# Zero fill of the unused rows of the adapter operand moved from the vector engine to GpSimd, with its own semaphore

A Trainium2 kernel in raw Bass, reviewed for correctness before it was run.

## The reference

~~~python
import numpy as np
import jax
import jax.numpy as jnp
def _softmax(x, axis=-1):
    return jax.nn.softmax(x, axis=axis)
def _gelu(x):
    return jax.nn.gelu(x, approximate=True)
def _silu(x):
    return jax.nn.silu(x)
def _sigmoid(x):
    return jax.nn.sigmoid(x)
def _layernorm(x, axis=-1, eps=1e-05):
    m = jnp.mean(x, axis=axis, keepdims=True)
    v = jnp.var(x, axis=axis, keepdims=True)
    return (x - m) / jnp.sqrt(v + eps)
def _scatter_add(tgt, idx, src, axis=0):
    return tgt.at[idx].add(src)
def _segment_sum(src, seg, n):
    return jax.ops.segment_sum(src, seg, n)
kernel_name = 'mk_cond_resid_d2_seqx_r4_0cd306'
def setup_inputs(seed: int=0):
    np.random.seed(seed)
    _w = jnp.asarray
    def _rec_inputs():
        import jax
        import jax.numpy as jnp
        _rk = jax.random.key(seed)
        x = -0.000125 + 0.9999 * jax.random.normal(jax.random.fold_in(_rk, 1), (128, 64, 512), jnp.float32)
        _lenS = 64 - jax.random.randint(jax.random.fold_in(_rk, 7), (128,), 0, max(1, 64 // 4) + 1, jnp.int32)
        _lenS2 = 64 - jax.random.randint(jax.random.fold_in(_rk, 8), (128,), 0, max(1, 64 // 4) + 1, jnp.int32)
        itok_B_0_7 = jax.random.randint(jax.random.fold_in(_rk, 11), (128,), 0, 8, jnp.int32)
        fside_8xS_0 = -0.00162727 + 0.0609077 * jax.random.normal(jax.random.fold_in(_rk, 12), (8, 64), jnp.float32)
        itok_B_0_6 = jax.random.randint(jax.random.fold_in(_rk, 13), (128,), 0, 7, jnp.int32)
        return (x, itok_B_0_7, fside_8xS_0, itok_B_0_6)
    x, itok_B_0_7, fside_8xS_0, itok_B_0_6 = _rec_inputs()
    def _L0_cond_setup():
        import jax, jax.numpy as jnp
        import numpy as np
        B, C, T = (64, 64, 512)
        D, N = (64, 8)
        key = jax.random.key(seed)
        k_x, k_s, k_w, k_b = jax.random.split(key, 4)
        scale = 1.0 / np.sqrt(C)
        x = jax.random.normal(k_x, (B, C, T), dtype=jnp.float32)
        subjects = jax.random.randint(k_s, (B,), 0, N, dtype=jnp.int64)
        weights = jax.random.normal(k_w, (N, C, D), dtype=jnp.float32) * scale
        bias = jax.random.normal(k_b, (N, D), dtype=jnp.float32) * scale
        return {'x': x, 'subjects': subjects, 'weights': weights, 'bias': bias}
    _L0_cond_all = _L0_cond_setup()
    _L0_cond_in = {k: v for k, v in _L0_cond_all.items() if k in ('weights',)}
    del _L0_cond_all
    def _L1_cond_setup():
        import jax, jax.numpy as jnp
        import numpy as np
        B, T, D_IN, D_OUT = (16, 512, 512, 512)
        N_ADAPTERS, RANK = (8, 16)
        key = jax.random.key(seed)
        k_x, k_w, k_a, k_b, k_s, k_idx = jax.random.split(key, 6)
        x = jax.random.normal(k_x, (B, T, D_IN), dtype=jnp.float32)
        W = jax.random.normal(k_w, (D_OUT, D_IN), dtype=jnp.float32) * (1.0 / np.sqrt(D_IN))
        A = jax.random.normal(k_a, (N_ADAPTERS, RANK, D_IN), dtype=jnp.float32) * 0.02
        Bm = jax.random.normal(k_b, (N_ADAPTERS, D_OUT, RANK), dtype=jnp.float32) * 0.02
        scalings = jnp.ones((N_ADAPTERS,), dtype=jnp.float32)
        adapter_idx = jax.random.randint(k_idx, (B,), 0, N_ADAPTERS, dtype=jnp.int32)
        return {'x': x, 'W': W, 'A': A, 'Bm': Bm, 'scalings': scalings, 'adapter_idx': adapter_idx}
    _L1_cond_all = _L1_cond_setup()
    _L1_cond_in = {k: v for k, v in _L1_cond_all.items() if k in ('W', 'A', 'Bm', 'scalings')}
    del _L1_cond_all
    return {'x': x, 'itok_B_0_7': itok_B_0_7, 'fside_8xS_0': fside_8xS_0, 'itok_B_0_6': itok_B_0_6, 'L0_cond_weights': _L0_cond_in['weights'], 'L1_cond_W': _L1_cond_in['W'], 'L1_cond_A': _L1_cond_in['A'], 'L1_cond_Bm': _L1_cond_in['Bm'], 'L1_cond_scalings': _L1_cond_in['scalings']}
def reference(x, itok_B_0_7, fside_8xS_0, itok_B_0_6, L0_cond_weights, L1_cond_W, L1_cond_A, L1_cond_Bm, L1_cond_scalings):
    import jax
    import jax.numpy as jnp
    def _L0_cond_ref(x, subjects, weights, bias):
        import jax, jax.numpy as jnp
        import numpy as np
        B, C, T = (64, 64, 512)
        D, N = (64, 8)
        w = weights[subjects]
        b = bias[subjects]
        out = jnp.einsum('bct,bcd->bdt', x, w)
        out = out + b[:, :, None]
        return out
    def _L1_cond_ref(x, W, A, Bm, scalings, adapter_idx):
        import jax, jax.numpy as jnp
        import numpy as np
        B, T, D_IN, D_OUT = (16, 512, 512, 512)
        N_ADAPTERS, RANK = (8, 16)
        H = jnp.einsum('btd,od->bto', x, W)
        A_b = A[adapter_idx]
        B_b = Bm[adapter_idx]
        s_b = scalings[adapter_idx]
        xa = jnp.einsum('btd,brd->btr', x, A_b)
        delta = jnp.einsum('btr,bor->bto', xa, B_b)
        delta = jax.lax.stop_gradient(delta * s_b[:, None, None])
        return H + delta
    x = x + _L0_cond_ref(x, itok_B_0_7, L0_cond_weights, fside_8xS_0)
    x = x + _L1_cond_ref(x, L1_cond_W, L1_cond_A, L1_cond_Bm, L1_cond_scalings, itok_B_0_6)
    return x
_drawn_inputs = setup_inputs
def setup_inputs(seed=0):
    import zlib
    import numpy as np
    out = dict(_drawn_inputs(seed))
    spreads = {'L1_cond_scalings': (1.0, 0.2)}
    factors = {}
    for name, (base, spread) in spreads.items():
        noise = np.random.default_rng([zlib.crc32(name.encode()), seed]).standard_normal(out[name].shape)
        drawn = base * np.exp(spread * noise) if base else spread * noise
        out[name] = jnp.asarray(drawn.astype(out[name].dtype))
    for name, factor in factors.items():
        out[name] = (out[name] * factor).astype(out[name].dtype)
    return out
~~~

## The kernel before

This version passed the check below.

Parts that the change does not touch are left out, as marked.

~~~python
from contextlib import ExitStack
import concourse.bass as bass
from concourse import mybir
F32 = mybir.dt.float32
F32R = mybir.dt.float32r
BF16 = mybir.dt.bfloat16
I32 = mybir.dt.int32
ALU = mybir.AluOpType
ACT = mybir.ActivationFunctionType
AX_X = mybir.AxisListType.X
ds = bass.ds
def cond_residual_layers(nc, x, subject, bias, adapter, w, W, A, Bm, scal, out):
    B, C, T = x.shape
    S = w.shape[0]
    K, R, _ = A.shape
    P = 128
    TC = T // P
    G = 4
    GR = G * R
    assert 2 * C == P and T % P == 0 and T * 4 == 2048 and GR <= 64 and K == S == 8
    PAIRS = B // 2
    MIXED = K // 2
    XR = 4
    OR = 4
    PR = 8
    L0_QUAD = 4
    HELD = 4
    HEAD = 4
    BODY = 8
    BODIES = 6
    TAIL = HEAD + BODY * BODIES
    assert PAIRS == 64 and BODIES == K - 2 and TAIL % 4 == 0 and TAIL <= PAIRS - MIXED
    with ExitStack() as ctx:
        def sb(name, shape, dt=F32):
            return ctx.enter_context(nc.sbuf_tensor(name, shape, dt))
        def sem(name):
            return ctx.enter_context(nc.semaphore(name))
        m_hi = sb("m_hi", [P, K * TC * T], F32R)
        m_lo = sb("m_lo", [P, K * TC * T], F32R)
        b_parts = sb("b_parts", [P, T], F32R)
        a_f = sb("a_f", [GR, T])
        a_parts = sb("a_parts", [P, T], F32R)
        b_nat = sb("b_nat", [P, K, TC * R])
        b_dup = sb("b_dup", [P, TC, P // G, G])
        o_ring = sb("o_ring", [P, OR, T])
        w_nat = o_ring
        p_all = sb("p_all", [P, S, C])
        bias_all = sb("bias_all", [P, S, C])
        p_pair = sb("p_pair", [P, PR, C])
        bias_pair = sb("bias_pair", [P, PR, P])
        x1 = sb("x1", [P, 2, TC, P])
        x1_hi = sb("x1_hi", [P, HELD, TC, P], F32R)
        x1_lo = sb("x1_lo", [P, HELD, TC, P], F32R)
        m_f = sb("m_f", [P, 2, T])
        low = m_f
        ident = sb("ident", [P, P])
        before = sb("before", [P, P])
        ones = sb("ones", [P, P])
        before_b = sb("before_b", [P, P], BF16)
        ones_b = sb("ones_b", [P, P], BF16)
        ident_b = sb("ident_b", [P, P], BF16)
        scal_all = sb("scal_all", [P, K])
        scal_row = sb("scal_row", [1, K])
        neg = sb("neg", [P, 2])
        iota_i = sb("iota_i", [P, B], I32)
        iota = sb("iota", [P, B])
        pid_i = sb("pid_i", [P, 1], I32)
        bits_i = sb("bits_i", [P, 2], I32)
        ids_i = sb("ids_i", [P, 2], I32)
        vals = sb("vals", [P, 4], BF16)
        firsts = sb("firsts", [P, K], BF16)
        onehot = sb("onehot", [P, K], BF16)
        cnt_i = sb("cnt_i", [P, 2, K], I32)
        even = sb("even", [P, K])
        key = sb("key", [P, K])
        picked = sb("picked", [P, 4, K])
        own = sb("own", [P, 12])
        place = sb("place", [P, B], BF16)
        batch = sb("batch", [1, B], I32)
        places = sb("places", [1, B], I32)
        subjects = sb("subjects", [1, B], I32)
        order = sb("order", [1, K], I32)
        with nc.sbuf_tensor("wt", [P, TC, T], F32) as wt, nc.sbuf_tensor("x_ring", [P, XR, T], F32) as x_ring:
            pass
        last_parts = sb("last_parts", [P, MIXED, TC, 2, 2, C], F32R)
        ps = ctx.enter_context(nc.psum_tensor("ps", [P, 8, 512], F32))
        FIRST = 2
        def b_bank(i):
            return 6 if isinstance(i, int) and i == 0 else 4
        def b_turned_at(i):
            return ps[:, b_bank(i), :].rearrange("p (c n) -> p n c", c=TC)
        def l0_count(j, u):
            if isinstance(j, int) and j < L0_QUAD:
                return max(j + 1, L0_QUAD if j > 1 else 0)
            return j - u % L0_QUAD + (2, 4)[u % 2]
        def l0_out(j, u):
            if isinstance(j, int) and j == L0_QUAD - 1:
                u = 0
            cols = TC * C * (u // 2 % 2)
            return ps[:, 6 * (u % 2):6 * (u % 2) + 2, cols:cols + TC * C]
        ids_in = sem("ids_in")
        subject_in = sem("subject_in")
        w_in = [sem(f"w_in{c}") for c in range(TC)]
        w0_in = sem("w0_in")
        bias_in = sem("bias_in")
        bnat_in = sem("bnat_in")
        scal_in = sem("scal_in")
        scal_spread = sem("scal_spread")
        scal_ready = sem("scal_ready")
        consts = sem("consts")
        consts_b = sem("consts_b")
        zeroed = sem("zeroed")
        p_ready = sem("p_ready")
        dve_step = sem("dve_step")
        oh_ready = sem("oh_ready")
        counted = sem("counted")
        place_ready = sem("place_ready")
        vals_ready = sem("vals_ready")
        firsts_ready = sem("firsts_ready")
        order_summed = sem("order_summed")
        batches_tabled = sem("batches_tabled")
        others_tabled = sem("others_tabled")
        order_ready = sem("order_ready")
        batches_ready = sem("batches_ready")
        others_ready = sem("others_ready")
        wt_turned = sem("wt_turned")
        wt_copied = sem("wt_copied")
        wt_copied_too = sem("wt_copied_too")
        b_dupped = sem("b_dupped")
        b_turned = sem("b_turned")
        b_rounded = sem("b_rounded")
        b_ready = sem("b_ready")
        warmed = sem("warmed")
        a_in = sem("a_in")
        a_rounded = sem("a_rounded")
        a_ready = sem("a_ready")
        m_summed = sem("m_summed")
        m_added = sem("m_added")
        m_hi_ready = sem("m_hi_ready")
        m_ready = sem("m_ready")
        x_first = [sem(f"x_first{i}") for i in range(XR)]
        x_in = sem("x_in")
        pair_ready = sem("pair_ready")
        l0_done = sem("l0_done")
        x1_ready = sem("x1_ready")
        x1_hi_ready = sem("x1_hi_ready")
        x1_lo_ready = sem("x1_lo_ready")
        last_hi_ready = sem("last_hi_ready")
        last_lo_ready = sem("last_lo_ready")
        l1_done = sem("l1_done")
        l1_odd_done = [sem(f"l1_odd_done{i}") for i in range(MIXED)]
        low_done = [[sem(f"low_done{half}_{i}") for i in range(MIXED)] for half in range(2)]
        low_ready = sem("low_ready")
        rest_zeroed = sem("rest_zeroed")
        out_ready = sem("out_ready")
        out_odd_ready = sem("out_odd_ready")
        even_out = [sem(f"even_out{i}") for i in range(OR)]
        odd_out = [sem(f"odd_out{i}") for i in range(OR)]
        def at_least(eng, s, v):
            if not isinstance(v, int) or v > 0:
                eng.wait_ge(s, v)
        def pairs(eng, step, head=HEAD):
            for j in range(head):
                step(j, j, None)
            with eng.Fori(0, BODIES) as n:
                for u in range(BODY):
                    step(n * BODY + (head + u), (head + u) % 8, n)
            for j in range(head + BODY * BODIES, PAIRS):
                step(j, j % 8, None)
        def tiles_of(j, u, n):
            if n is not None:
                return {6: [(n + 2, 0)], 7: [(n + 2, 1)], 0: [(n + 2, 2)], 1: [(n + 2, 3)]}.get(u, [])
            return {1: [(1, 0), (1, 1)], 2: [(1, 2), (1, 3)]}.get(j, [])
        def sums_of(j, u, n):
            if n is not None:
                return {7: [(n + 2, 0)], 0: [(n + 2, 1)], 1: [(n + 2, 2)], 2: [(n + 2, 3)]}.get(u, [])
            return {2: [(1, 0), (1, 1)], 3: [(1, 2), (1, 3)]}.get(j, [])
        def n_of_mixed(j):
            return j - (PAIRS - MIXED) if isinstance(j, int) and j >= PAIRS - MIXED else None
        def words(eng, regs, where, most):
            eng.load(regs, where)
            return [eng.snap(r, min_val=0, max_val=most) for r in regs]
        def load_half(eng, slot, half, b, landed):
            eng.dma_start(x_ring[C * half:C * half + C, slot, :], x[ds(b, 1)]
                          .rearrange("b c t -> (b c) t")).then_inc(landed, 16)
        def load_x(eng, slot, b, landed):
            for half in range(2):
                load_half(eng, slot, half, b[half], landed)
        def after(j, u, each):
            return j * (each // XR) + (each - each // XR * (u % XR))
        block = ctx.enter_context(nc.Block())
        @block.sync
        def _(sp):
            with nc.allow_non_contiguous_dma(reason="indices, one per partition"):
                sp.dma_start(ids_i[:, 0:1], adapter.rearrange("(b a) -> b a", a=1)).then_inc(ids_in, 16)
            sp.dma_start(w_nat[:, 0, :], W[0:P, :]).then_inc(w_in[0], 16)
            sp.dma_start(p_all[0:C], w.rearrange("s c d -> c s d")).then_inc(w0_in, 16)
            sp.dma_start(w_nat[:, 1, :], W[P:2 * P, :]).then_inc(w_in[1], 16)
            regs = [sp.alloc_register(f"sp_word{i}") for i in range(2 * L0_QUAD)]
            def load_a(i):
                k, = words(sp, regs[:1], order[0:1, ds(i, 1)], K - 1)
                at_least(sp, a_ready, i)
                sp.dma_start(a_f[:], A[ds(k, 1)].rearrange("k r t -> r k t").to_broadcast([R, G, T])).then_inc(a_in, 16)
            def load_quad(j):
                b = words(sp, regs, batch[0:1, ds(j * 2, 2 * L0_QUAD)], B - 1)
                first = isinstance(j, int) and j == XR
                for i in range(L0_QUAD - 1) if first else (0, 2, 1, 3):
                    sp.wait_ge(l0_done, i + 1 if first else j - XR + (1, 3, 2, 4)[i])
                    load_x(sp, i, b[2 * i:2 * i + 2], x_in)
            sp.wait_ge(order_ready, 1)
            load_a(0)
            sp.wait_ge(batches_ready, 1)
            b = words(sp, regs, batch[0:1, 0:2 * L0_QUAD], B - 1)
            for i in range(2):
                load_half(sp, i, 0, b[2 * i], x_first[i])
            for i in range(2, XR):
                load_x(sp, i, b[2 * i:2 * i + 2], x_first[i])
            load_a(1)
            load_quad(XR)
            def step(j, u, n):
                if n is not None and u == 0:
                    load_a(n + 2)
                if u % L0_QUAD == 2 and (not isinstance(j, int) or j + XR + 2 < PAIRS):
                    load_quad(j + XR + 2)
                b, = words(sp, regs[:1], batch[0:1, ds(j * 2, 1)], B - 1)
                sp.wait_ge(out_ready, j + 1)
                sp.dma_start(out[ds(b, 1)].rearrange("b c t -> (b c) t"),
                             o_ring[0:C, u % OR, :]).then_inc(even_out[u % OR], 16)
            pairs(sp, step, 0)
            for slot in range(OR):
                sp.wait_ge(even_out[slot], 16 * (PAIRS // OR))
                sp.wait_ge(odd_out[slot], 16 * (PAIRS // OR))
        @block.gpsimd
        def _(pool):
            nc.gpsimd.iota(iota_i[:], [[1, B]], base=0, channel_multiplier=0).then_inc(consts, 1)
            nc.gpsimd.iota(pid_i[:], [[0, 1]], base=0, channel_multiplier=1).then_inc(consts, 1)
            nc.gpsimd.memset(ones[:], 1.0).then_inc(consts, 1)
            nc.gpsimd.memset(ident[:], 0.0).then_inc(consts, 1)
            pool.wait_ge(consts, 4)
            nc.gpsimd.affine_select(out=before[:], in_=ones[:], compare_op=ALU.is_gt, fill=0.0, base=0,
                                    pattern=[[1, P]], channel_multiplier=-1).then_inc(consts, 1)
            nc.gpsimd.affine_select(out=ident[:], in_=ident[:], compare_op=ALU.not_equal, fill=1.0, base=0,
                                    pattern=[[-1, P]], channel_multiplier=1).then_inc(consts, 1)
            pool.wait_ge(bnat_in, 16)
            regs = [pool.alloc_register(f"pool_word{i}") for i in range(8)]
            order_reg = [pool.alloc_register("pool_place")]
            def dup_b(i):
                k, = words(pool, order_reg, order[0:1, ds(i, 1)], K - 1)
                if isinstance(i, int) and i == 0:
                    pool.wait_ge(zeroed, 1)
                    pool.wait_ge(scal_ready, 1)
                at_least(pool, b_turned, i)
                nc.gpsimd.tensor_tensor(b_dup[:, :, 0:R, :],
                                        b_nat[:, ds(k, 1), :].rearrange("p k (c r) -> p (k c) r", c=TC)
                                        .unsqueeze(3).to_broadcast([P, TC, R, G]),
                                        scal_all[:, ds(k, 1)].unsqueeze(2).unsqueeze(3).to_broadcast([P, TC, R, G]),
                                        ALU.mult).then_inc(b_dupped, 1)
            pool.wait_ge(order_ready, 1)
            dup_b(0)
            pool.wait_ge(b_dupped, 1)
            pool.wait_ge(others_ready, 2)
            def step(j, u, n):
                slot = u % PR
                at_least(pool, x1_ready, j - (PR - 1 if n is None else min(PR - 1, HEAD - 1 + (u - HEAD) % BODY)))
                if u % 4 == 0:
                    pool.load(regs, subjects[0:1, ds(j * 2, 8)])
                s = [pool.snap(r, min_val=0, max_val=S - 1) for r in regs[2 * (u % 4):2 * (u % 4) + 2]]
                if n is None and j == 0:
                    pool.wait_ge(p_ready, 2)
                def place_p(half):
                    rows = slice(C * half, C * half + C)
                    nc.gpsimd.tensor_copy(p_pair[rows, slot, :], p_all[rows, ds(s[half], 1), :]
                                          .rearrange("p s d -> p (s d)")).then_inc(pair_ready, 1)
                at_least(pool, pair_ready, j * 4)
                place_p(1)
                place_p(0)
                pool.wait_ge(pair_ready, j * 4 + 1)
                if isinstance(j, int) and j == 0:
                    pool.wait_ge(bias_in, 16)
                for half in range(2):
                    nc.gpsimd.tensor_copy(bias_pair[:, slot, C * half:C * half + C], bias_all[:, ds(s[half], 1), :]
                                          .rearrange("p s d -> p (s d)")).then_inc(pair_ready, 1)
                if n is None and j == HEAD - 1:
                    dup_b(1)
                    pool.wait_ge(b_dupped, 2)
                if n is not None and u == 7:
                    dup_b(n + 2)
                    pool.wait_ge(b_dupped, n + 3)
            pairs(pool, step)
        @block.vector
        def _(dve):
            steps = [0]
            def did(ins):
                steps[0] += 1
                ins.then_inc(dve_step, 1)
                return steps[0]
            def need(number):
                dve.wait_ge(dve_step, number)
            def tt(o, a, b, op):
                return did(nc.vector.tensor_tensor(o, a, b, op))
            counts, earlier = ps[:, 0, 0:K], ps[:, 0, K:2 * K]
            own_key, rank, was_first, ahead_even, ahead_odd, own_even, all_even, at_even, is_last, moved, at, place_of = (
                own[:, i:i + 1] for i in range(12))
            dve.wait_ge(consts, 2)
            iota_done = did(nc.vector.tensor_copy(iota[:], iota_i[:]))
            did(nc.vector.tensor_copy(vals[:, 0:1], pid_i[:]))
            nc.vector.memset(b_dup[:], 0.0).then_inc(zeroed, 1)
            bits = [did(nc.vector.tensor_scalar(bits_i[:, part:part + 1], pid_i[:], 2 - part, None, ALU.bitwise_and))
                    for part in range(2)]
            need(bits[1])
            for part in range(2):
                nc.vector.tensor_scalar(neg[:, part:part + 1], bits_i[:, part:part + 1], -0.5 - 0.5 * part, None,
                                        ALU.mult).then_inc(zeroed, 1)
            dve.wait_ge(consts, 6)
            nc.vector.tensor_copy(ones_b[:], ones[:]).then_inc(consts_b, 1)
            nc.vector.tensor_copy(before_b[:], before[:]).then_inc(consts_b, 1)
            nc.vector.tensor_copy(ident_b[:], ident[:]).then_inc(consts_b, 1)
            nc.vector.memset(a_parts[GR:P, :].bitcast(F32), 0.0).then_inc(zeroed, 1)
            dve.wait_ge(ids_in, 16)
            need(iota_done)
            nc.vector.tensor_scalar(onehot[:], iota[:, 0:K], ids_i[:, 0:1], None, ALU.is_equal).then_inc(oh_ready, 1)
            did(nc.vector.tensor_copy(vals[:, 3:4], ids_i[:, 0:1]))
            dve.wait_ge(counted, 1)
            key_done = did(nc.vector.scalar_tensor_tensor(out=key[:], in0=counts, scalar=float(K), in1=iota[:, 0:K],
                                                          op0=ALU.mult, op1=ALU.subtract))
            cnt_done = did(nc.vector.tensor_copy(cnt_i[:, 0], counts))
            dve.wait_ge(oh_ready, 1)
            need(key_done)
            own_done = did(nc.vector.scalar_tensor_tensor(out=picked[:, 0], in0=key[:], scalar=0.0, in1=onehot[:],
                                                          op0=ALU.add, op1=ALU.mult, accum_out=own_key))
            rank_done = did(nc.vector.scalar_tensor_tensor(out=picked[:, 1], in0=earlier, scalar=0.0, in1=onehot[:],
                                                           op0=ALU.add, op1=ALU.mult, accum_out=rank))
            need(cnt_done)
            odd_done = did(nc.vector.tensor_scalar(cnt_i[:, 1], cnt_i[:, 0], 1, None, ALU.bitwise_and))
            need(own_done)
            place_done = did(nc.vector.tensor_scalar(picked[:, 2], key[:], own_key, None, ALU.is_gt, ALU.add,
                                                     accum_out=place_of))
            need(rank_done)
            first_done = did(nc.vector.tensor_scalar(was_first, rank, 0.0, None, ALU.is_equal))
            need(odd_done)
            even_done = tt(even[:], counts, cnt_i[:, 1], ALU.subtract)
            need(place_done)
            need(first_done)
            nc.vector.scalar_tensor_tensor(out=firsts[:], in0=iota[:, 0:K], scalar=place_of,
                                           in1=was_first.to_broadcast([P, K]),
                                           op0=ALU.is_equal, op1=ALU.mult).then_inc(firsts_ready, 1)
            need(even_done)
            ahead_done = did(nc.vector.scalar_tensor_tensor(out=picked[:, 3], in0=key[:], scalar=own_key, in1=even[:],
                                                            op0=ALU.is_gt, op1=ALU.mult, accum_out=ahead_even))
            own_even_done = did(nc.vector.scalar_tensor_tensor(out=picked[:, 0], in0=even[:], scalar=0.0, in1=onehot[:],
                                                               op0=ALU.add, op1=ALU.mult, accum_out=own_even))
            ahead_odd_done = did(nc.vector.scalar_tensor_tensor(out=picked[:, 1], in0=key[:], scalar=own_key,
                                                                in1=cnt_i[:, 1], op0=ALU.is_gt, op1=ALU.mult,
                                                                accum_out=ahead_odd))
            all_done = did(nc.vector.tensor_reduce(all_even, even[:], AX_X, ALU.add))
            need(ahead_done)
            at_even_done = tt(at_even, ahead_even, rank, ALU.add)
            need(own_even_done)
            last_done = tt(is_last, rank, own_even, ALU.is_equal)
            need(all_done)
            need(at_even_done)
            moved_done = did(nc.vector.scalar_tensor_tensor(out=moved, in0=ahead_odd, scalar=all_even, in1=at_even,
                                                            op0=ALU.add, op1=ALU.subtract))
            need(moved_done)
            need(did(nc.vector.scalar_tensor_tensor(out=at, in0=moved, scalar=is_last, in1=at_even,
                                                    op0=ALU.mult, op1=ALU.add)))
            nc.vector.tensor_scalar(place[:], iota[:], at, None, ALU.is_equal).then_inc(place_ready, 1)
            nc.vector.tensor_copy(vals[:, 2:3], place_of).then_inc(vals_ready, 1)
            dve.wait_ge(subject_in, 16)
            nc.vector.tensor_copy(vals[:, 1:2], ids_i[:, 1:2]).then_inc(vals_ready, 1)
            dve.wait_ge(batches_tabled, 1)
            nc.vector.tensor_copy(batch[:], ps[0:1, 1, 0:B]).then_inc(batches_ready, 1)
            dve.wait_ge(others_tabled, 1)
            nc.vector.tensor_copy(subjects[:], ps[0:1, 7, B:2 * B]).then_inc(others_ready, 1)
            nc.vector.tensor_copy(places[:], ps[0:1, 7, 2 * B:3 * B]).then_inc(others_ready, 1)
            def a_split(i):
                dve.wait_ge(a_rounded, i + 1)
                nc.vector.scalar_tensor_tensor(out=a_parts[0:GR, :], in0=a_parts[0:GR, :], scalar=neg[0:GR, 0:1], in1=a_f[:],
                                               op0=ALU.mult, op1=ALU.add).then_inc(a_ready, 1)
            def b_split(i):
                dve.wait_ge(b_rounded, i + 1)
                nc.vector.scalar_tensor_tensor(out=b_parts[:], in0=b_parts[:], scalar=neg[:, 1:2], in1=b_turned_at(i),
                                               op0=ALU.mult, op1=ALU.add).then_inc(b_ready, 1)
            def m_add(t, chunk):
                dve.wait_ge(m_summed, t + 1)
                dve.wait_ge(m_ready, t - 1)
                nc.vector.tensor_tensor(m_f[:, chunk % 2], ps[:, 4 + chunk % 2, :], wt[:, chunk, :],
                                        ALU.add).then_inc(m_added, 1)
            def m_split(t, chunk):
                dve.wait_ge(m_hi_ready, t + 1)
                cols = ds(t * T, T) if not isinstance(t, int) else slice(t * T, t * T + T)
                nc.vector.tensor_tensor(m_lo[:, cols], m_f[:, chunk % 2], m_hi[:, cols], ALU.subtract).then_inc(m_ready, 1)
            def m_split_first(chunk):
                dve.wait_ge(m_hi_ready, chunk + 1)
                cols = slice(chunk * T, chunk * T + T)
                nc.vector.tensor_tensor(m_lo[:, cols], ps[:, FIRST + chunk, :], m_hi[:, cols],
                                        ALU.subtract).then_inc(m_ready, 1)
            def x1_add(j, u):
                dve.wait_ge(l0_done, l0_count(j, u))
                at_least(dve, x1_lo_ready, j - 1)
                if n_of_mixed(j) is not None:
                    at_least(dve, last_lo_ready, n_of_mixed(j) - 1)
                nc.vector.tensor_tensor(x1[:, u % 2].rearrange("p c (h d) -> p c h d", h=2),
                                        l0_out(j, u).rearrange("p h (c d) -> p c h d", c=TC),
                                        bias_pair[:, u % PR, :].rearrange("p (h d) -> p h d", h=2).unsqueeze(1)
                                        .to_broadcast([P, TC, 2, C]), ALU.add).then_inc(x1_ready, 1)
            def x1_split(j, u):
                dve.wait_ge(x1_hi_ready, j + 1)
                nc.vector.tensor_tensor(x1_lo[:, u % HELD], x1[:, u % 2], x1_hi[:, u % HELD],
                                        ALU.subtract).then_inc(x1_lo_ready, 1)
                if n_of_mixed(j) is not None:
                    dve.wait_ge(last_hi_ready, n_of_mixed(j) + 1)
                    parts = last_parts[:, n_of_mixed(j)]
                    nc.vector.tensor_tensor(parts[:, :, :, 1], x1[:, u % 2].rearrange("p c (h d) -> p c h d", h=2),
                                            parts[:, :, :, 0], ALU.subtract).then_inc(last_lo_ready, 1)
            def sum_out(j, u):
                i = n_of_mixed(j)
                dve.wait_ge(even_out[u % OR], after(j - OR, u, 16))
                dve.wait_ge(odd_out[u % OR], after(j - OR, u, 16))
                dve.wait_ge(l1_done, j + 1)
                dve.wait_ge(low_ready, 2 * i + 1)
                nc.vector.tensor_tensor(o_ring[0:C, u % OR, :], ps[0:C, 2 + u % 2, :], low[0:C, 0],
                                        ALU.add).then_inc(out_ready, 1)
                dve.wait_ge(l1_odd_done[i], 1)
                dve.wait_ge(rest_zeroed, 2)
                dve.wait_ge(low_ready, 2 * i + 2)
                nc.vector.tensor_tensor(o_ring[C:2 * C, u % OR, :], ps[0:C, 4 + u % 2, :], low[0:C, 1],
                                        ALU.add).then_inc(out_odd_ready, 1)
            dve.wait_ge(zeroed, 4)
            dve.wait_ge(w0_in, 16)
            for side in (1, 0):
                nc.vector.tensor_tensor(p_all[C * side:C * side + C], p_all[0:C],
                                        ident[0:C, 0:C].unsqueeze(1).to_broadcast([C, S, C]),
                                        ALU.add).then_inc(p_ready, 1)
            dve.wait_ge(b_turned, 1)
            nc.vector.tensor_copy(b_parts[:], b_turned_at(0)).then_inc(b_rounded, 1)
            b_split(0)
            dve.wait_ge(wt_turned, 1)
            nc.vector.tensor_copy(wt[:, 0, :], ps[:, FIRST, :]).then_inc(wt_copied_too, 1)
            a_split(0)
            x1_add(0, 0)
            m_split_first(0)
            x1_split(0, 0)
            m_split_first(1)
            x1_add(1, 1)
            m_split_first(2)
            m_split_first(3)
            x1_split(1, 1)
            x1_add(2, 2)
            a_split(1)
            b_split(1)
            x1_add(3, 3)
            x1_split(2, 2)
            x1_split(3, 3)
            def step(j, u, n):
                early = isinstance(j, int) and j < 2
                if n is None and j == TAIL:
                    nc.vector.memset(ps[0:C, 4:6, :], 0.0).then_inc(rest_zeroed, 1)
                    nc.vector.memset(low[0:C, 0], 0.0).then_inc(rest_zeroed, 1)
                for place_at, chunk in sums_of(j, u, n):
                    m_add(place_at * TC + chunk, chunk)
                for ahead in {1: (), 2: (2, 3)}.get(u % L0_QUAD, (3,)):
                    if not early and (not isinstance(j, int) or j + ahead < PAIRS):
                        x1_add(j + ahead, u + ahead)
                if not early and (not isinstance(j, int) or j + 2 < PAIRS):
                    x1_split(j + 2, u + 2)
                for place_at, chunk in sums_of(j, u, n):
                    m_split(place_at * TC + chunk, chunk)
                if n is not None and u == HEAD + 1:
                    a_split(n + 2)
                    b_split(n + 2)
                if n_of_mixed(j) is not None:
                    sum_out(j, u)
            pairs(dve, step)
        @block.scalar
        def _(act):
            with nc.allow_non_contiguous_dma(reason="indices, one per partition"):
                act.dma_start(ids_i[:, 1:2], subject.rearrange("(b a) -> b a", a=1)).then_inc(subject_in, 16)
            act.dma_start(scal_row[:], scal.rearrange("(a k) -> a k", a=1)).then_inc(scal_in, 16)
            act.dma_start(b_nat[:], Bm.rearrange("k (p c) r -> p k (c r)", c=TC)).then_inc(bnat_in, 16)
            for o in range(2, TC):
                act.dma_start(w_nat[:, o, :], W[o * P:o * P + P, :]).then_inc(w_in[o], 16)
            act.dma_start(bias_all[:], bias.rearrange("s d -> (s d)").rearrange("(a n) -> a n", a=1)
                          .to_broadcast([P, S * C]).rearrange("p (s d) -> p s d", s=S)).then_inc(bias_in, 16)
            regs = [act.alloc_register(f"act_word{i}") for i in range(4)]
            last_places = [[act.alloc_register(f"act_place{i}_{half}") for half in range(2)] for i in range(MIXED)]
            last_regs = [act.alloc_register(f"act_batch{i}") for i in range(2 * MIXED)]
            act.wait_ge(consts, 3)
            nc.scalar.activation(x1[:, 0, 0, 0:1], ones[:, 0:1], ACT.Copy).then_inc(warmed, 1)
            def a_round(i):
                act.wait_ge(a_in, 16 + i * 16)
                at_least(act, m_summed, i * TC)
                nc.scalar.activation(a_parts[0:GR, :], a_f[:], ACT.Copy).then_inc(a_rounded, 1)
            def b_round(i):
                act.wait_ge(b_turned, i + 1)
                at_least(act, m_summed, i * TC)
                nc.scalar.activation(b_parts[:], b_turned_at(i), ACT.Copy).then_inc(b_rounded, 1)
            def m_round_first(chunk):
                act.wait_ge(m_summed, chunk + 1)
                nc.scalar.activation(m_hi[:, chunk * T:chunk * T + T], ps[:, FIRST + chunk, :],
                                     ACT.Copy).then_inc(m_hi_ready, 1)
            def m_round(t, chunk):
                act.wait_ge(m_added, t - TC + 1)
                cols = ds(t * T, T) if not isinstance(t, int) else slice(t * T, t * T + T)
                nc.scalar.activation(m_hi[:, cols], m_f[:, chunk % 2], ACT.Copy).then_inc(m_hi_ready, 1)
            def x1_round(j, u):
                act.wait_ge(x1_ready, j + 1)
                at_least(act, l1_done, j - HELD + 1)
                nc.scalar.activation(x1_hi[:, u % HELD], x1[:, u % 2], ACT.Copy).then_inc(x1_hi_ready, 1)
                if n_of_mixed(j) is not None:
                    act.wait_ge(m_added, (K - 1) * TC)
                    act.wait_ge(l0_done, PAIRS)
                    nc.scalar.activation(last_parts[:, n_of_mixed(j), :, :, 0], x1[:, u % 2].rearrange("p c (h d) -> p c h d", h=2),
                                         ACT.Copy).then_inc(last_hi_ready, 1)
            def copy_out(j, u):
                at_least(act, even_out[u % OR], after(j - OR, u, 16))
                at_least(act, odd_out[u % OR], after(j - OR, u, 16))
                act.wait_ge(l1_done, j + 1)
                nc.scalar.activation(o_ring[:, u % OR, :], ps[:, 2 + u % 2, :], ACT.Copy).then_inc(out_ready, 1)
            def copy_low(j, u):
# ... lines 521 to 593 left out
        def _(pe):
# ... lines 595 to 637 left out
            def m_product_first(chunk):
                if chunk == 0:
                    pe.wait_ge(wt_copied_too, 1)
                else:
                    pe.wait_ge(wt_copied, chunk)
                nc.tensor.matmul(ps[:, FIRST + chunk, :], a_parts[:, chunk * P:chunk * P + P], b_parts[:],
                                 start=False, stop=True, skip_group_check=True).then_inc(m_summed, 1)
            def m_product(t, chunk):
                at_least(pe, m_added, t - TC - 1)
                nc.tensor.matmul(ps[:, 4 + chunk % 2, :], a_parts[:, chunk * P:chunk * P + P], b_parts[:],
                                 start=True, stop=True).then_inc(m_summed, 1)
            def first_inputs(j):
# ... lines 650 to 751 left out
_INS = ['x', 'itok_B_0_7', 'fside_8xS_0', 'itok_B_0_6', 'L0_cond_weights', 'L1_cond_W', 'L1_cond_A', 'L1_cond_Bm',
        'L1_cond_scalings']
_OUTS = [((128, 64, 512), 'float32')]
def kernel(**inputs):
# ... lines 756 to 761 left out
    for name in _INS:
        a = _np.ascontiguousarray(inputs[name])
        arrays[f"in_{name}_dram"] = a
        args.append(nc.dram_tensor(f"in_{name}_dram", a.shape, _mybir.dt.from_np(a.dtype), kind="ExternalInput").ap())
    for i, (shape, dtype) in enumerate(_OUTS):
        dt = _mybir.dt.from_np(_np.dtype(dtype))
        args.append(nc.dram_tensor(f"out_{i}_dram", shape, dt, kind="ExternalOutput").ap())
# ... lines 769 to 772 left out
~~~

## The change

The product that builds the merged matrices contracts over all 128 partitions of `a_parts`, while only the first `GR` = 64 rows carry per-adapter data, so the rows from `GR` up start as zeros. The change takes that one-time memset off the vector engine, whose opening sequence sorts the batches and is on the critical path, and gives it to GpSimd, which is waiting for `b_nat` at that point. A new semaphore `rows_zeroed` reports the fill, and the vector engine waits for it where it used to wait for the fourth count of `zeroed`.

~~~diff
--- before.py
+++ after.py
@@ -109,8 +109,9 @@
         scal_ready = sem("scal_ready")
         consts = sem("consts")
         consts_b = sem("consts_b")
         zeroed = sem("zeroed")
+        rows_zeroed = sem("rows_zeroed")
         p_ready = sem("p_ready")
         dve_step = sem("dve_step")
         oh_ready = sem("oh_ready")
         counted = sem("counted")
@@ -240,8 +241,9 @@
             nc.gpsimd.affine_select(out=before[:], in_=ones[:], compare_op=ALU.is_gt, fill=0.0, base=0,
                                     pattern=[[1, P]], channel_multiplier=-1).then_inc(consts, 1)
             nc.gpsimd.affine_select(out=ident[:], in_=ident[:], compare_op=ALU.not_equal, fill=1.0, base=0,
                                     pattern=[[-1, P]], channel_multiplier=1).then_inc(consts, 1)
+            nc.gpsimd.memset(a_parts[GR:P, :].bitcast(F32), 0.0).then_inc(rows_zeroed, 1)
             pool.wait_ge(bnat_in, 16)
             regs = [pool.alloc_register(f"pool_word{i}") for i in range(8)]
             order_reg = [pool.alloc_register("pool_place")]
             def dup_b(i):
@@ -314,9 +316,8 @@
             dve.wait_ge(consts, 6)
             nc.vector.tensor_copy(ones_b[:], ones[:]).then_inc(consts_b, 1)
             nc.vector.tensor_copy(before_b[:], before[:]).then_inc(consts_b, 1)
             nc.vector.tensor_copy(ident_b[:], ident[:]).then_inc(consts_b, 1)
-            nc.vector.memset(a_parts[GR:P, :].bitcast(F32), 0.0).then_inc(zeroed, 1)
             dve.wait_ge(ids_in, 16)
             need(iota_done)
             nc.vector.tensor_scalar(onehot[:], iota[:, 0:K], ids_i[:, 0:1], None, ALU.is_equal).then_inc(oh_ready, 1)
             did(nc.vector.tensor_copy(vals[:, 3:4], ids_i[:, 0:1]))
@@ -425,9 +426,10 @@
                 dve.wait_ge(rest_zeroed, 2)
                 dve.wait_ge(low_ready, 2 * i + 2)
                 nc.vector.tensor_tensor(o_ring[C:2 * C, u % OR, :], ps[0:C, 4 + u % 2, :], low[0:C, 1],
                                         ALU.add).then_inc(out_odd_ready, 1)
-            dve.wait_ge(zeroed, 4)
+            dve.wait_ge(zeroed, 3)
+            dve.wait_ge(rows_zeroed, 1)
             dve.wait_ge(w0_in, 16)
             for side in (1, 0):
                 nc.vector.tensor_tensor(p_all[C * side:C * side + C], p_all[0:C],
                                         ident[0:C, 0:C].unsqueeze(1).to_broadcast([C, S, C]),
~~~

## The check

The check is the build for the chip, then a run in the instruction-level simulator with its race detector on. The run must end, and the outputs must be finite and agree with the reference within bounds. The ways it can end:

A. it passes
B. a data race: two accesses to the same memory (SBUF, PSUM or DRAM) that nothing orders, a PSUM bank conflict among them
C. a semaphore race: a wait that different increments can meet, or an increment or clear that is not ordered with a wait and can change what the wait sees
D. deadlock or hang: instructions wait on each other for ever, whether the build finds the cycle, the simulator stops, or the run times out
E. NaN or inf turns up in an output or on the way
F. wrong values: finite, but they differ from the reference by more than the check allows
G. a read of memory that was never written or still holds another tile's data, or an access out of bounds
H. the build refuses the kernel: no space, an operand or instruction that the hardware rules do not allow, or a check of the builder such as low-precision accumulation
I. the chip stops the program with an error

## The review, before the run

**Ordering of the moved write.** The writer of `a_parts[GR:P, :]` is now GpSimd: `nc.gpsimd.memset(a_parts[GR:P, :].bitcast(F32), 0.0).then_inc(rows_zeroed, 1)`. The reader is the tensor engine, in `m_product_first` and `m_product`, which take all 128 rows of `a_parts[:, chunk * P:chunk * P + P]`.

The increment sits on the memset itself, so it marks completion. The vector engine passes `dve.wait_ge(rows_zeroed, 1)` before `p_all`, `b_split(0)`, the `wt` copy and `a_split(0)`. The first product waits for `wt_copied_too`, which the vector engine raises only after that wait. The chain is therefore GpSimd memset, `rows_zeroed`, vector engine, `wt_copied_too`, tensor engine. Later products follow in tensor-engine program order. `a_ready` is also raised behind the same wait.

**Other writers of `a_parts`.** `a_round` on the scalar engine and `a_split` on the vector engine touch only `[0:GR]`, partitions 0 to 63. The memset covers partitions 64 to 127. The two sets share no bytes, so the memset needs no order against them. Nothing shown rewrites the upper rows, so one fill serves all eight adapters.

**Counts on `zeroed`.** Before the change there were four increments: the `b_dup` memset, two for `neg`, and the `a_parts` memset. Now there are three, all on the vector engine, and the wait is lowered to `dve.wait_ge(zeroed, 3)`. Three is the full total, so it still proves that both columns of `neg` are complete before `b_split(0)` and `a_split(0)` read them. GpSimd's `pool.wait_ge(zeroed, 1)` needs the `b_dup` memset, which remains the first increment.

**Counts on `rows_zeroed`.** There is one increment, outside every loop, and one wait for 1. No other increment can meet it and nothing clears it.

**Deadlock.** Before the memset, GpSimd waits only for `consts` at 4, and its own first four instructions raise that. The memset stands before `pool.wait_ge(bnat_in, 16)` and before the waits for `order_ready`, `zeroed` and `scal_ready`. The vector engine can therefore wait for it without closing a cycle. GpSimd's own wait for `zeroed` is met by an early vector instruction, well before the vector engine blocks on `rows_zeroed`.

**Vector engine without the memset.** Its neighbours do not depend on it. `consts_b` still gets three increments, and the one-hot instruction keeps `ids_in` and `need(iota_done)`. `dve_step` numbering is unchanged, because the removed instruction did not go through `did`.

**Legality.** The operand is SBUF, fp32 through the same bitcast as before, with 64 partitions starting at 64 and a contiguous 512-element row. GpSimd may write SBUF; the Trainium skill's GPSIMD Engine Reference lists memset among its operations. No PSUM is involved.

The Q7 cores do not synchronise between consecutive instructions, but the memset reads nothing that earlier GpSimd instructions wrote. One more semaphore makes 81 in the visible declarations, against the 256 on the core, of which some are reserved.

**Space and aliasing.** `a_parts` is not among the tensors whose space is released and taken again; only `wt` and `x_ring` are, under `last_parts`. No layout changes.

**Numerics.** The same zeros land in the same rows before the first product, so the sums are unchanged. A shared vector/GpSimd port affects time only.

**Least trusted place.** Parts of the scalar and tensor programs are not shown. A surviving `wait_ge(zeroed, 4)` there would never be met. The visible code gives no reason for one: `neg` is read only by the vector engine, `b_dup` reaches the tensor engine through `b_dupped`, and the old vector wait for 4 already carried the fill to the tensor engine. The visible part of the scalar program and the whole sync and GpSimd programs contain no such wait.

Chances: A 94%, B 1.5%, C 0.5%, D 2%, E 0.3%, F 0.5%, G 0.5%, H 0.5%, I 0.2%.

Forecast: A

## The result

The version failed with a data race.

~~~text
RaceCondition: Serialization hazard (Pool instruction with Q7 core 4 writing SBUF partitions 64-79 then Pool instruction with Q7 core 0 writing SBUF partitions 64-79): the earlier instruction is Pool instruction #11 and engine Pool is only synchronized with Pool instructions through #9 when the current instruction issues; two Q7 cores both reading, or both writing, the same 16 SBUF partitions at the same time can corrupt data and hang the Pool engine (seen on trn2 hardware). Make the Pool engine wait for the earlier instruction's completion before it issues the current one.
Earlier instruction:
I-756 :  PL TensorScalarAffineSelect out=[dt.float32@ident_set:[[128, 128], [1, 128]]] in=[R[Pool_val_1065353216_757], dt.float32@ident_set:[[128, 128], [1, 128]]] base=0 pattern=[[-1, 128]] channel_multiplier=1 compare_op=AluOpType.not_equal fill_value=nan  update:S[consts]++1
Current instruction:
I-759 :  PL Memset out=[dt.float32@a_parts_set+32768:[[512, 64], [1, 512]]] mode=Const constant=0  update:S[rows_zeroed]++1
~~~

## The repair

A later version passed the same check. Against the failing version:

~~~diff
--- before.py
+++ after.py
@@ -236,19 +236,21 @@
             nc.gpsimd.iota(iota_i[:], [[1, B]], base=0, channel_multiplier=0).then_inc(consts, 1)
             nc.gpsimd.iota(pid_i[:], [[0, 1]], base=0, channel_multiplier=1).then_inc(consts, 1)
             nc.gpsimd.memset(ones[:], 1.0).then_inc(consts, 1)
             nc.gpsimd.memset(ident[:], 0.0).then_inc(consts, 1)
             pool.wait_ge(consts, 4)
             nc.gpsimd.affine_select(out=before[:], in_=ones[:], compare_op=ALU.is_gt, fill=0.0, base=0,
                                     pattern=[[1, P]], channel_multiplier=-1).then_inc(consts, 1)
             nc.gpsimd.affine_select(out=ident[:], in_=ident[:], compare_op=ALU.not_equal, fill=1.0, base=0,
                                     pattern=[[-1, P]], channel_multiplier=1).then_inc(consts, 1)
+            pool.wait_ge(consts, 6)
             nc.gpsimd.memset(a_parts[GR:P, :].bitcast(F32), 0.0).then_inc(rows_zeroed, 1)
+            pool.wait_ge(rows_zeroed, 1)
             pool.wait_ge(bnat_in, 16)
             regs = [pool.alloc_register(f"pool_word{i}") for i in range(8)]
             order_reg = [pool.alloc_register("pool_place")]
             def dup_b(i):
                 k, = words(pool, order_reg, order[0:1, ds(i, 1)], K - 1)
                 if isinstance(i, int) and i == 0:
                     pool.wait_ge(zeroed, 1)
                     pool.wait_ge(scal_ready, 1)
                 at_least(pool, b_turned, i)
~~~

## Why

**The fault.** The new line is `nc.gpsimd.memset(a_parts[GR:P, :].bitcast(F32), 0.0).then_inc(rows_zeroed, 1)`. It directly follows two `affine_select` instructions on the same engine, with no wait between.

`GR = G * R` is 4 × 16 = 64, so the memset covers 64 partitions starting at 64. The message shows this as `a_parts_set+32768:[[512, 64], [1, 512]]`, and 32768 / 512 = 64.

The hazard lies in which Q7 core serves a partition. The earlier instruction, the `ident` select, covers partitions 0 to 127, and the tool has core 4 writing partitions 64-79 for it. For the memset the tool has core 0 writing the same partitions 64-79. That fits a rule in which cores are counted from the instruction's start partition, so an instruction that starts at 64 moves every core by four places. The rule is inferred from the message and from the waits around `place_p`; no printed text states it outright.

Core 0 may finish its share of the select and start on the memset while core 4 is still writing its share of `ident` in partitions 64-79. Two cores then write the same 16 partitions at once. `ident` and `a_parts` are different tensors, so no byte is shared. The tool objects to the partition group, and calls it a serialization hazard.

**The counts.** The last wait before the memset is `pool.wait_ge(consts, 4)`. It covers the two iotas and the two memsets. The selects raise `consts` to 5 and 6, and GpSimd waited for neither. The tool states this as synchronised through #9 while the earlier instruction is #11. That #10 is the `before` select is likely, but the numbering is not printed.

In the version before, the same fill ran on the vector engine, so no GpSimd instruction in that stretch started at partition 64.

**The repair.** `pool.wait_ge(consts, 6)` removes the reported hazard. GpSimd makes all six printed increments of `consts`, so, if the lines left out add none, 6 is reached only when both selects have completed. This cures the fault and does not merely silence the check: GpSimd now waits for completion before it issues the memset, which is what the message asks for.

`pool.wait_ge(rows_zeroed, 1)` guards the other side. The next GpSimd data instruction is the `tensor_tensor` of `dup_b(0)` over 128 partitions. There the cores return to their unshifted places, and cores 4 to 7 would write partitions 64 to 127 while cores 0 to 3 might still be in the memset. The visible waits in between are for `bnat_in`, `order_ready`, `zeroed` and `scal_ready`. The increment that meets the wait for `zeroed` is not ordered after the memset.

The signals of `order_ready` and `scal_ready` are in lines left out. No run with the first wait alone is shown, so whether the check needs the second wait is not settled; that variant is not run.

The vector engine's `dve.wait_ge(zeroed, 3)` and `dve.wait_ge(rows_zeroed, 1)` have nothing to do with the failure and stay unchanged in the repair.

## On a chip

The tool message says that two Q7 cores writing the same 16 partitions at once can corrupt data and hang the Pool engine, and that this was seen on trn2 hardware. The Trainium skill's GPSIMD Engine Reference agrees that consecutive Pool instructions are no barrier between cores. Whether this kernel's two instructions overlap enough in time to do harm is not run.

## The review in hindsight

The step that went wrong reads: "The Q7 cores do not synchronise between consecutive instructions, but the memset reads nothing that earlier GpSimd instructions wrote." It named the right mechanism, then tested only read-after-write. It assumed that two writes to different tensors cannot conflict, and that a given partition always belongs to the same core. The Trainium skill's GPSIMD Engine Reference describes such a fixed mapping, so the second assumption was natural, but the code speaks against it.

The visible GpSimd program showed the discipline. `place_p(1)` writes partitions 64 to 127. Before it stands `at_least(pool, pair_ready, j * 4)`, and before the 128-partition copies into `bias_pair` stands `pool.wait_ge(pair_ready, j * 4 + 1)`, which is the count of `place_p(1)`. The bias copies neither read nor write `p_pair`, so no data dependency explains that wait. Each `dup_b` in the printed code is likewise followed by a wait on `b_dupped`. Asking why those waits exist would have shown that the new memset, also starting at 64, had none on either side.

The checks of `zeroed`, `rows_zeroed` and the path to the tensor engine were sound.

## What to carry to other kernels

When an instruction moves to GpSimd, compare its partition range with those of every GpSimd instruction that may still be running beside it, before and after, not just the adjacent ones. A wait in existing code that no data dependency explains may be evidence of a hardware rule, and new code beside it should be checked against the same rule.
